# A change to a kernel

A Trainium2 kernel in raw Bass for eight cores. Each change is traced through the code before it is run; then its result is given, and at the end why.

## The inputs

From the reference program:

~~~python
kernel_name = 'mk_recurrent_d1_jaxref_2048_cbf732'
def setup_inputs(seed: int = 0):
    np.random.seed(seed)
    _w = jnp.asarray
    def _L0_attn_setup():
        import jax, jax.numpy as jnp
        import numpy as np
        D_MODEL = 2048
        NHEAD = 16
        LN_EPS = 1e-05
        key = jax.random.key(seed)
        ks = jax.random.split(key, 6)
        scale = 1.0 / np.sqrt(D_MODEL)
        return {'x': jax.random.normal(ks[0], (4, 4096, D_MODEL), dtype=jnp.float32), 'Wq': jax.random.normal(ks[1], (D_MODEL, D_MODEL), dtype=jnp.float32) * scale, 'Wv': jax.random.normal(ks[2], (D_MODEL, D_MODEL), dtype=jnp.float32) * scale, 'Wg': jax.random.normal(ks[3], (D_MODEL, D_MODEL), dtype=jnp.float32) * scale, 'Wo': jax.random.normal(ks[4], (D_MODEL, D_MODEL), dtype=jnp.float32) * scale, 'beta': jnp.full((NHEAD,), -0.2, dtype=jnp.float32), 'ln_g': jnp.ones((D_MODEL,), dtype=jnp.float32), 'ln_b': jnp.zeros((D_MODEL,), dtype=jnp.float32)}
    _L0_attn_in = _L0_attn_setup()
    def _L0_ffn_setup():
        import jax, jax.numpy as jnp
        import numpy as np
        DIM = 2048
        INNER = 4 * DIM
        EPS = 1e-05
        def simple_rms_norm(x):
            d = x.shape[-1]
            n = jnp.linalg.norm(x, axis=-1, keepdims=True)
            return x / jnp.maximum(n, 1e-12) * jnp.sqrt(jnp.asarray(d, x.dtype))
        def activation_quant(x):
            scale = 127.0 / jnp.clip(jnp.max(jnp.abs(x), axis=-1, keepdims=True), EPS)
            return jnp.clip(jnp.round(x * scale), -128, 127) / scale
        def weight_quant(w):
            scale = 1.0 / jnp.clip(jnp.mean(jnp.abs(w)), EPS)
            return jnp.clip(jnp.round(w * scale), -1, 1) / scale
        def ste(x, q):
            return x + jax.lax.stop_gradient(q - x)
        def bitlinear158(x, w):
            xn = simple_rms_norm(x)
            xq = ste(xn, activation_quant(xn))
            wq = ste(w, weight_quant(w))
            return jnp.einsum('bsi,oi->bso', xq, wq)
        key = jax.random.key(seed)
        k1, k2, k3 = jax.random.split(key, 3)
        x = jax.random.normal(k1, (4, 2048, DIM), dtype=jnp.float32)
        w1 = jax.random.normal(k2, (INNER, DIM), dtype=jnp.float32) * DIM ** (-0.5)
        w2 = jax.random.normal(k3, (DIM, INNER), dtype=jnp.float32) * INNER ** (-0.5)
        return {'x': x, 'w1': w1, 'w2': w2}
    _L0_ffn_in = _L0_ffn_setup()
    _d = {
        "L0_attn_x": _L0_attn_in["x"],
        "L0_attn_Wq": _L0_attn_in["Wq"],
        "L0_attn_Wv": _L0_attn_in["Wv"],
        "L0_attn_Wg": _L0_attn_in["Wg"],
        "L0_attn_Wo": _L0_attn_in["Wo"],
        "L0_attn_beta": _L0_attn_in["beta"],
        "L0_attn_ln_g": _L0_attn_in["ln_g"],
        "L0_attn_ln_b": _L0_attn_in["ln_b"],
        "L0_ffn_w1": _L0_ffn_in["w1"],
        "L0_ffn_w2": _L0_ffn_in["w2"],
    }
    _x0 = _d["L0_attn_x"]
    _d["L0_attn_x"] = jax.random.normal(jax.random.fold_in(jax.random.key(seed), 1), (2, 16384, 2048), dtype=_x0.dtype)
    del _x0
    return _d
~~~

## The kernel

This version passes the check below. Parts that the changes do not touch are left out, as marked.

~~~python
import numpy as np
import ml_dtypes
import concourse.bass as bass
import concourse.mybir as mybir
from concourse.bass_utils import run_bass_kernel_spmd
from contextlib import ExitStack
F32 = mybir.dt.float32
BF16 = mybir.dt.bfloat16
FP16 = mybir.dt.float16
FP8 = mybir.dt.float8e4
AF = mybir.ActivationFunctionType
ALU = mybir.AluOpType
AX = mybir.AxisListType
D = 2048
INNER = 8192
NCORE = 8
TOK = 4096
PREF = 12288
NPT = PREF // 128
LN_EPS = 1e-5
SQD = 45.254833995939045
SQI = 90.50966799187809
OFF = 1536.0
MAGIC = 12582912.0
AMIN = 1e-5 * 1e-12 * LN_EPS ** 0.5 / SQD
TWO25, TWO50 = 2.0 ** 25, 2.0 ** 50
Q, GV, GG, GO = 0, 1, 2, 3
NRING = 5
NPF = 11
# ... lines 30 to 32 left out
ORDER = (P1, P2, P6, P5, P7, P4, P3)
SLOT = {P1: 0, P2: 1, P3: 2, P6: 3, P5: 4, P7: 5, P4: 6}
STAGES = ((0, Q), (0, GG), (0, GV), (0, GO), (1, Q), (1, GV), (1, GG), (1, GO))
ABS1 = {(0, GV): 40, (1, Q): 24}
QUANT1 = {(1, Q): 16, (1, GV): 10, (1, GG): 8, (1, GO): 30}
ABS2 = {(1, GV): 16, (1, GG): 16}
NABS2F, DQ = 32, 16
class Tally:
    def __init__(self, sem, table):
        self.sem, self.n, self.table = sem, 0, table
    def up(self, *name, k=1):
        self.n += k
        if name:
            self.table[name] = self.n
        return k
    def mark(self, *name):
        self.table[name] = self.n
    def at(self, *name):
        return self.table.get(name, 1)
def share(total, s, steps=64):
    return range(total * s // steps, total * (s + 1) // steps)
def base_of(table, stage):
    return sum(table.get(k, 0) for k in STAGES[:STAGES.index(stage)])
# ... lines 56 to 66 left out
def q0_steps():
    return [(c, n) for n in range(4) for c in range(4)] + [(c, n) for c in range(4, 16) for n in range(4)]
def steps(hf, st):
    if hf == 0 and st == Q:
        return q0_steps()
    if hf == 0 and st == GV:
        return [(c, 2 * hp + n) for hp in range(2) for c in range(16) for n in range(2)]
    return [(c, n) for c in range(16) for n in range(4)]
def pieces():
    out = []
    for hf, st in STAGES:
        out += [(hf, st, q) for q in range(32 if (hf, st) == (0, GV) else 16)]
    return out
PIECES = pieces()
RING = {p: r for r, p in enumerate(PIECES)}
def piece_at(hf, st, s):
    return RING[hf, st, s // 2 if (hf, st) == (0, GV) else s // 4]
def out_order(hf):
    if hf == 0:
        first = [(o, t) for t8 in (0, 8) for o in (0, 1) for t in range(t8, t8 + 8, 2)]
        return first + [(o, t) for o in (2, 3) for t in range(0, 16, 2)]
    return [(o, t) for o in range(4) for t in range(0, 16, 2)]
def turn_pair(j):
    return 10 + j * 18 // 15
def weight_slots():
    slot, before, held, nxt = [], [], {}, 0
    for r, (hf, st, q) in enumerate(PIECES):
# ... lines 94 to 104 left out
def pair_tiles(g):
    tb, p = divmod(g, 4)
    return 8 * tb + p, 8 * tb + 4 + p
def build():
    tables = {}
    _program(bass.Bass("TRN2", target_bir_lowering=False), tables)
    nc = bass.Bass("TRN2", target_bir_lowering=False)
    _program(nc, tables)
    return nc
def _program(nc, tables):
    def dt(name, shape, dtyp, kind):
        return nc.dram_tensor(name, shape, dtyp, kind=kind).ap()
# ... lines 117 to 134 left out
    with ExitStack() as ctx:
        base = (nc.sbuf_base + 63) // 64 * 64
        spot = [0]
        def at(name, width, dtyp, off):
            return nc.alloc_sbuf_tensor_at(name, [128, width], dtyp, offset=base + off)
        OX, OY, ORING, OZ, OP, OBG, OWP, OSM = 0, 65536, 131072, 151552, 167936, 176128, 192512, 205824
# ... lines 141 to 170 left out
        T1 = [at(f"T1_{p}", 2048, FP16, 14336 * p) for p in range(4)]
        T2 = [at(f"T2_{p}", 2048, FP16, 14336 * p + 4096) for p in range(4)]
        S1 = [at(f"S1_{p}", 1024, FP16, 14336 * p + 8192) for p in range(4)]
        S2 = [at(f"S2_{p}", 1024, FP16, 14336 * p + 10240) for p in range(4)]
        S4 = [at(f"S4_{p}", 1024, FP16, 14336 * p + 12288) for p in range(4)]
        spots = ([57344, 61440] + [OZ + 4096 * i for i in (2, 3, 0, 1)] + [OY + 4096 * i for i in range(5)] + [OP, OP + 4096])
        wf = [at(f"wf{i}", 4096, FP8, spots[i]) for i in range(NW1)]
        u = [at(f"u{i}", 2048, F32, 86016 + 8192 * i) for i in range(4)]
        m1s = [at(f"m1s{i}", 512, F32, 118784 + 2048 * i) for i in range(2)]
        u3s = [at(f"u3s{i}", 512, F32, 122880 + 2048 * i) for i in range(2)]
        u2s = [at(f"u2s{i}", 512, F32, 126976 + 2048 * i) for i in range(4)]
        h = [at(f"h{i}", 2048, BF16, 135168 + 4096 * i) for i in range(3)]
        hsq = at("hsq", 1024, BF16, 147456)
        HM = at("HM", 256, F32, 149504)
        HS = at("HS", 256, F32, 150528)
        R1 = [at(f"R1_{p}", 8192, FP16, 57344 * p) for p in range(2)]
        R2 = [at(f"R2_{p}", 8192, FP16, 57344 * p + 16384) for p in range(2)]
        V1 = [at(f"V1_{p}", 4096, FP16, 57344 * p + 32768) for p in range(2)]
        V2 = [at(f"V2_{p}", 4096, FP16, 57344 * p + 40960) for p in range(2)]
        V4 = [at(f"V4_{p}", 4096, FP16, 57344 * p + 49152) for p in range(2)]
        hs = [at(f"hs{i}", 4096, BF16, 114688 + 8192 * i) for i in range(3)]
        hq = [at(f"hq{i}", 4096, FP16, 114688 + 8192 * i) for i in range(3)]
        wg = [at(f"wg{i}", 4096, FP8, 139264 + 4096 * i) for i in range(NW2)]
        n1s = [at(f"n1s{i}", 512, F32, 172032 + 2048 * i) for i in range(2)]
        n2s = [at(f"n2s{i}", 512, F32, 176128 + 2048 * i) for i in range(2)]
        cb = [at(f"cb{i}", 512, F32, 180224 + 2048 * i) for i in range(8)]
        xres = [at(f"xres{i}", 512, F32, 196608 + 2048 * i) for i in range(3)]
        sin = [at(f"sin{i}", 512, BF16, 202752 + 1024 * i) for i in range(3)]
        def small(name, width, dtyp=F32):
            size = {F32: 4, BF16: 2, FP16: 2}[dtyp]
            t = at(name, width, dtyp, OSM + spot[0])
            spot[0] += (width * size + 31) // 32 * 32
            return t
        idb = small("idb", 128, BF16)
        idh = small("idh", 128, FP16)
        ones = small("ones", 128)
        iota = small("iota", 1)
        onb = small("onb", 128, BF16)
        beta = small("beta", 16)
        lng = small("lng", 16)
        lnb = small("lnb", 16)
        lam = small("lam", 16)
        lnl = small("lnl", 16)
        expb = small("expb", 16)
        carry = small("carry", 16)
        zT = small("zT", 256, BF16)
        absw = small("absw", 128)
        RS = small("RS", 32)
        AM = small("AM", 32)
        VX = small("VX", 32)
        E1 = small("E1", 32)
        AH = small("AH", 32)
        E2 = small("E2", 32)
        fh = small("fh", 96)
        bst = small("bst", 24)
        mv = [small(f"mv{i}", 2) for i in range(2)]
        lx = small("lx", 1)
        aq = small("aq", 2)
        pst = small("pst", 24)
        pmv = [small(f"pmv{i}", 8) for i in range(2)]
        psx = [small(f"psx{i}", 2) for i in range(2)]
        prs = [small(f"prs{i}", 8) for i in range(2)]
        E4 = small("E4", 64)
        L4 = small("L4", 64)
        BASE = [small(f"BASE{i}", 64, BF16) for i in range(2)]
        zsum = small("zsum", 8)
        cons = small("cons", 2)
        wcol = small("wcol", 8)
        assert OSM + spot[0] <= 212800, spot[0]
        ps = [ctx.enter_context(nc.psum_tensor(f"ps{i}", [128, 512], F32)) for i in range(8)]
        psb = [t.bitcast(BF16) for t in ps]
        psh = [t.bitcast(FP16) for t in ps]
        def tally(name):
            return Tally(ctx.enter_context(nc.semaphore(name)), tables.setdefault(name, {}))
        T = tally("t_done")
        V = tally("v_done")
        S = tally("s_done")
        G = tally("g_done")
        CL = tally("consts_loaded")
        XS = [[tally(f"x_loaded{k}_{i}") for i in range(len(xs[k]))] for k in range(2)]
        XQ = [[tally(f"xq_stored{k}_{i}") for i in range(2)] for k in range(2)]
        PF = [tally(f"pref_loaded{i}") for i in range(NPF)]
        BG = [tally(f"bg_loaded{i}") for i in range(2)]
        BF = [tally(f"bg_loaded_f{i}") for i in range(2)]
        RG = [tally(f"ring_loaded{i}") for i in range(NRING + 8)]
        QS = [tally(f"quant_stored{i}") for i in range(2)]
        GS = [tally(f"gate_stored{i}") for i in range(2)]
        GL = [tally(f"gate_loaded{i}") for i in range(8)]
        SS = [tally(f"s_stored{i}") for i in range(4)]
        TL = [tally(f"pair_loaded{i}") for i in range(8)]
        WF = [tally(f"w1_loaded{i}") for i in range(NW1)]
        HD = [tally(f"h_stored{i}") for i in range(3)]
        HL = [tally(f"h_loaded{i}") for i in range(3)]
        WG = [tally(f"w2_loaded{i}") for i in range(NW2)]
        XR = [tally(f"res_loaded{i}") for i in range(3)]
        SI = [tally(f"s_loaded{i}") for i in range(3)]
        OS = [tally(f"out_stored{i}") for i in range(8)]
        OB = ((0, 1), (2, 3), (4, 5), (6, 7))
        XB = ((2, 4), (4, 6))
        def xn_at(c, n):
            return xn[:, 2048 * c + 512 * n:2048 * c + 512 * n + 512]
        def y_at(c, n):
            return y[:, 2048 * c + 512 * n:2048 * c + 512 * n + 512]
        def tok(t, n):
            return t[:, 512 * n:512 * n + 512]
        def col(t, i):
            return t[:, i:i + 1]
        def of(lists, i):
            k = i // 16
            return lists[k][(i - 16 * k) % len(lists[k])]
        def lag(lists, i):
            k = i // 16
            return i - len(lists[k]) if i - 16 * k >= len(lists[k]) else None
        tasks = {}
        order_bg = []
        for hf, st in STAGES:
            for s in range(64):
                for t in weight_tasks(hf, st, s):
                    tasks.setdefault((hf, st, s), []).append((len(order_bg),) + t)
                    order_bg.append(t)
        for d in range(64):
            for t in ([("a", 96 + u) for u in share(NABS2F, d, DQ)] if d < DQ
                      else [("q", 64 + u) for u in share(64, d - DQ, 64 - DQ)]):
                tasks.setdefault(("f1", d), []).append((len(order_bg),) + t)
                order_bg.append(t)
        g_half1 = min(t[0][0] for k, t in tasks.items() if k[0] == 1)
        def bg_loaded(g):
            return (BG if g < tasks[("f1", 0)][0][0] else BF)[g % 2]
        def bg_free(b, g):
            if g >= 2:
                if order_bg[g - 2][0] == "a":
                    b.wait_ge(S.sem, S.at("bg", g - 2))
                else:
                    b.wait_ge(V.sem, V.at("bg", g - 2))
        def units_of(piece):
            return [(QS[j % 2], QS[j % 2].at("u", j)) for j in (8 * piece + 6, 8 * piece + 7)]
        def sync(b):
            def load_x(i):
                k, before = i // 16, lag(xs, i)
                if before is not None:
                    b.wait_ge(V.sem, V.at("xqm", before))
                    b.wait_ge(S.sem, S.at("xnm", before))
                elif k == 1:
                    b.wait_ge(V.sem, V.at("yg", 0, 63))
                t = of(XS, i)
                b.dma_start(out=of(xs, i)[:, :], in_=x_d[128 * i:128 * i + 128, :]).then_inc(t.sem, t.up("x", i, k=16))
            def store_xq(i):
                b.wait_ge(S.sem, S.at("xqe", i, 1))
                t = of(XQ, i)
                b.dma_start(out=xq_d[i], in_=of(xqT, i)[:, :]).then_inc(t.sem, t.up("xq", i, k=16))
            def load_bg(g, unit):
                bg_free(b, g)
                if g < 2:
                    b.wait_ge(T.sem, T.at("pz", NPT // 4 - 1))
                elif g in (g_half1, g_half1 + 1):
                    b.wait_ge(T.sem, T.at("mm", 0, GO, 63))
                b.dma_start(out=bg[g % 2][:, :], in_=w12_d[unit]).then_inc(bg_loaded(g).sem, bg_loaded(g).up("bg", g, k=16))
            def load_pair(g):
                tb, p = divmod(g, 4)
                for k, i in enumerate(pair_tiles(g)):
                    if tb > 0:
                        b.wait_ge(T.sem, T.at("pfree", g - 4))
                    elif k == 0:
                        b.wait_ge(T.sem, T.at("mm", 1, GG, 63))
                    t = of(XQ, i)
                    b.wait_ge(t.sem, t.at("xq", i))
                    dst = (T1, T2)[k][p]
                    b.dma_start(out=dst[:, :], in_=xq_d[i]).then_inc(TL[2 * p + k].sem, TL[2 * p + k].up("t", g, k=16))
            for i in range(3):
                load_x(i)
            for i in range(16):
                if i + 3 < 16:
                    load_x(i + 3)
                store_xq(i)
            for s in range(1, 64, 2):
                k = s // 2 % 2
                b.wait_ge(S.sem, S.at("ev", 0, GG, s))
                b.dma_start(out=g_d[s // 4, :, 1024 * (s // 2 % 2):1024 * (s // 2 % 2) + 1024], in_=gst[k][:, :]
                            ).then_inc(GS[k].sem, GS[k].up("g", s, k=16))
            def load_gate(q):
                c, n = q % 16, q // 16
                if q >= 8:
                    b.wait_ge(V.sem, V.at("yg", 0, q - 8))
                if q == 0:
                    b.wait_ge(T.sem, T.at("pz", NPT // 4 - 1))
                    b.wait_ge(T.sem, T.at("ztr"))
                    for k in range(2):
                        b.wait_ge(GS[k].sem, GS[k].at("g", 61 + 2 * k))
                b.dma_start(out=gl[q % 8][:, :], in_=g_d[c, :, 512 * n:512 * n + 512]
                            ).then_inc(GL[q % 8].sem, GL[q % 8].up("g", q, k=16))
            for hf, st in STAGES:
                for s in range(64):
                    if (hf, st, s) == (1, GO, 8):
                        for g in range(4):
                            load_pair(g)
                    for g, kind, unit in tasks.get((hf, st, s), ()):
                        load_bg(g, unit)
                    if (hf, st) == (0, GV) and s >= 32:
                        load_gate(s - 32)
                if (hf, st) == (0, GV):
                    for q in range(32, 64):
                        load_gate(q)
                    load_x(16)
                    load_x(17)
                    for i in range(16, 32):
                        if i + 2 < 32:
                            load_x(i + 2)
                        store_xq(i)
            def load_w1(w):
                ic, k = (w // 7) % 8, w % 7
                if w >= NW1:
                    b.wait_ge(T.sem, T.at("wfree", w - NW1))
                elif w >= 11:
                    for i in range(4):
                        b.wait_ge(SS[i].sem, SS[i].at("s", 1, 60 + i))
                elif w >= 4:
                    b.wait_ge(T.sem, T.at("mm", 1, GO, 63))
                elif w >= 2:
                    b.wait_ge(T.sem, T.at("blk", RING[1, GO, 8]))
                if w < 56:
                    for t, v in units_of(ic):
                        b.wait_ge(t.sem, v)
                b.dma_start(out=wf[w % NW1][:, :], in_=wq1_d[ic, SLOT[ORDER[k]]]
                            ).then_inc(WF[w % NW1].sem, WF[w % NW1].up("w", w, k=16))
            nw = 0
            for chunk in range(32):
                tb, ic = divmod(chunk, 8)
                while nw < 7 * chunk + 7:
                    if tb > 0 and ic == 0 and nw == 7 * chunk + 6:
                        load_pair(4 * tb)
                        load_pair(4 * tb + 1)
                    load_w1(nw)
                    nw += 1
                if tb > 0 and ic == 0:
                    load_pair(4 * tb + 2)
                    load_pair(4 * tb + 3)
            for j in (126, 127):
                b.wait_ge(QS[j % 2].sem, QS[j % 2].at("u", j))
            def load_h(g):
                blk, q = divmod(g, 8)
                k, pr, half = q // 4, (q // 2) % 2, q % 2
                t = pair_tiles(2 * blk + pr)[k]
                if g >= 3:
                    b.wait_ge(T.sem, T.at("ht", 4 * (g - 3) + 3))
                else:
                    b.wait_ge(V.sem, V.at("hmx", 63, 1, 1))
                    b.wait_ge(S.sem, S.at("sq", 63, 1, 1))
                if g == 2:
                    b.wait_ge(HD[0].sem, HD[0].at("h", 63, 0))
                if q == 0:
                    d = min(63, 16 * ((2 * blk + 1) // 4) + 15)
                    for dd in (d - 1, d):
                        for pp in range(2):
                            i = (2 * dd + pp) % 3
                            b.wait_ge(HD[i].sem, HD[i].at("h", dd, pp))
                b.dma_start(out=hs[g % 3][:, :], in_=h_d[128 * t:128 * t + 128, 4096 * half:4096 * half + 4096]
                            ).then_inc(HL[g % 3].sem, HL[g % 3].up("h", g, k=16))
            def piece_of(tc):
                blk, jj = divmod(tc, 32)
                if jj >= 24:
                    return 56 * blk + (jj - 24) // 2
                return 56 * (blk - 1) + 28 + (8 + jj // 2 if jj < 16 else 24 + (jj - 16) // 2)
            for g in range(3):
                load_h(g)
            follow = {}
            for g in range(11, 64):
                follow.setdefault(piece_of(4 * (g - 3) + 3) + NW2, []).append(g)
            for v in range(8 * 56):
                if v == NW2:
                    for g in range(3, 11):
                        load_h(g)
                if v >= NW2:
                    b.wait_ge(T.sem, T.at("vfree", v - NW2))
                else:
                    b.wait_ge(S.sem, S.at("sq", 63, 1, 1))
                    b.wait_ge(V.sem, V.at("hmx", 63, 1, 1))
                    b.wait_ge(T.sem, T.at(P3, 63, 1))
                    if v == 2:
                        b.wait_ge(V.sem, V.at("hn2"))
                op, k, kp = (v // 28) % 2, (v // 4) % 7, v % 4
                b.dma_start(out=wg[v % NW2][:, :], in_=wq2_d[op, SLOT[ORDER[k]], kp]
                            ).then_inc(WG[v % NW2].sem, WG[v % NW2].up("w", v, k=16))
                for g in follow.get(v, ()):
                    load_h(g)
            for q in range(8):
                b.wait_ge(OS[q].sem, OS[q].at("o", 120 + q))
        def pool(b):
            def load_w(r):
                hf, st, piece = PIECES[r]
                if wprev[r] is not None:
                    b.wait_ge(T.sem, T.at("blk", wprev[r]))
                elif r >= NRING and hf == 0:
                    b.wait_ge(S.sem, S.at("abs", 39))
                elif r >= NRING:
                    b.wait_ge(V.sem, V.at("yg", 1, 63))
                b.dma_start(out=wr[wslot[r]][:, :], in_=W_d[st][piece % 16]
                            ).then_inc(RG[wslot[r]].sem, RG[wslot[r]].up("w", r, k=16))
            def load_pref(i):
                if i >= NPF:
                    b.wait_ge(T.sem, T.at("pt", i - NPF))
                b.dma_start(out=pf[i % NPF][:, :], in_=xp_d[PREF - 128 * i - 128:PREF - 128 * i, :]
                            ).then_inc(PF[i % NPF].sem, PF[i % NPF].up("p", i, k=16))
            def store_unit(j):
                b.wait_ge(V.sem, V.at("unit", j))
                if j < 64:
                    ic, kt = divmod(j, 8)
                    dst = wq1_d[ic, :, :, 512 * kt:512 * kt + 512]
                else:
                    op, kt = divmod(j - 64, 32)
                    dst = wq2_d[op, :, kt // 8, :, 512 * (kt % 8):512 * (kt % 8) + 512]
                b.dma_start(out=dst.rearrange("s p f -> p s f"), in_=wst[j % 2][:, :].rearrange("p (s f) -> p s f", s=7)
                            ).then_inc(QS[j % 2].sem, QS[j % 2].up("u", j, k=16))
            def store_units(hf, st, s):
                for g, kind, unit in tasks.get((hf, st, s), ()):
                    if kind == "q":
                        store_unit(unit)
            def subtract_mean(q):
                c, n = q % 16, q // 16
                b.wait_ge(V.sem, V.at("ymean", 0, n))
                if q >= 2:
                    b.wait_ge(V.sem, V.at("nrm2", 0, q - 2))
                b.wait_ge(V.sem, V.at("yb", 0, c, n))
                b.tensor_tensor(nrm0[q % 2][:, :], y_at(c, n), tok(sumy, n), ALU.subtract).then_inc(G.sem, G.up("nrm1", 0, q))
            for r in range(NRING):
                load_w(r)
            for i in range(NPF):
                load_pref(i)
            nxt = NRING
            for blk in range(32):
                if blk >= 5:
                    for i in range(4 * (blk - 5) + NPF, min(NPT, 4 * (blk - 5) + NPF + 4)):
                        load_pref(i)
                load_w(nxt)
                nxt += 1
            for hf, st in STAGES[2:]:
                for s, (c, n) in enumerate(steps(hf, st)):
                    r_now = piece_at(hf, st, s)
                    if (hf, st) == (0, GV) and s >= 37:
                        subtract_mean(s - 37)
                    if st == GV and c > 0:
                        b.wait_ge(S.sem, S.at("ysq", hf, s))
                        b.wait_ge(G.sem, G.n)
                        b.tensor_tensor(tok(sumq, n), tok(sumq, n), sqt[s % 2][:, :], ALU.add
                                        ).then_inc(G.sem, G.up("sumq", hf, s))
                    if st != GO:
                        limit = r_now + NRING if s % (2 if (hf, st) == (0, GV) else 4) == 0 else 0
                    else:
                        limit = RING[hf, GO, 0] + {0: 9, 15 + 8 * (hf == 0): 13, 31: 16, 47: 19}.get(s, 0)
                    while nxt < min(len(PIECES), limit):
                        load_w(nxt)
                        nxt += 1
                    if hf == 1 and s > 0:
                        store_units(hf, st, s - 1)
                if (hf, st) == (0, GV):
                    for q in range(27, 64):
                        if q == 30:
                            while nxt < RING[0, GO, 9]:
                                load_w(nxt)
                                nxt += 1
                        subtract_mean(q)
                if hf == 1:
                    store_units(hf, st, 63)
            def load_bg(g, unit):
                bg_free(b, g)
                b.dma_start(out=bg[g % 2][:, :], in_=w12_d[unit]).then_inc(bg_loaded(g).sem, bg_loaded(g).up("bg", g, k=16))
            def store_h(d, pr):
                tb, ic, p = d // 16, (d // 2) % 8, 2 * (d % 2) + pr
                i = (2 * d + pr) % 3
                b.wait_ge(S.sem, S.at("h", d, pr, 1))
                for k, t in enumerate(pair_tiles(4 * tb + p)):
                    dst = h_d[128 * t:128 * t + 128, :].rearrange("p (a f) -> p a f", a=2)[:, :, 512 * ic:512 * ic + 512]
                    b.dma_start(out=dst, in_=h[i][:, 1024 * k:1024 * k + 1024].rearrange("p (a f) -> p a f", a=2)
                                ).then_inc(HD[i].sem, HD[i].up("h", d, pr, k=16))
            for d in range(64):
                for g, kind, unit in tasks[("f1", d)]:
                    load_bg(g, unit)
                if d > 0:
                    store_h(d - 1, 0)
                    store_h(d - 1, 1)
                    for g, kind, unit in tasks[("f1", d - 1)]:
                        if kind == "q":
                            store_unit(unit)
            store_h(63, 0)
            store_h(63, 1)
            for g, kind, unit in tasks[("f1", 63)]:
                store_unit(unit)
            def ask(f):
                t, c0 = fin_place(f)
                i = f % 3
                if f >= 3:
                    b.wait_ge(V.sem, V.at("out", f - 3))
                else:
                    for j in (126, 127):
                        b.wait_ge(QS[j % 2].sem, QS[j % 2].at("u", j))
                for k in range(4):
                    b.wait_ge(SS[k].sem, SS[k].n)
                b.dma_start(out=xres[i][:, :], in_=x_d[128 * t:128 * t + 128, c0:c0 + 512]
                            ).then_inc(XR[i].sem, XR[i].up("x", f, k=16))
                b.dma_start(out=sin[i][:, :], in_=s_d[128 * t:128 * t + 128, c0:c0 + 512]
                            ).then_inc(SI[i].sem, SI[i].up("s", f, k=16))
            for f in range(3):
                ask(f)
            for f in range(128):
                t, c0 = fin_place(f)
                q = f % 8
                b.wait_ge(V.sem, V.at("out", f))
                if f + 3 < 128:
                    ask(f + 3)
                b.dma_start(out=out_d[128 * t:128 * t + 128, c0:c0 + 512], in_=cb[q][:, :]
                            ).then_inc(OS[q].sem, OS[q].up("o", f, k=16))
        def fin_place(f):
            seg, q = divmod(f, 8)
            blk, op = divmod(seg, 2)
            which, pr = divmod(q, 2)
            tiles = pair_tiles(2 * blk + pr)
            second, right = ((0, 0), (1, 1), (1, 0), (0, 1))[which]
            return tiles[second], 1024 * right + 512 * op
        def make_sums(b, own):
            def sums(g):
                p = g % 4
                if g >= 4:
                    b.wait_ge(T.sem, T.at("pfree", g - 4))
                for k in range(2):
                    b.wait_ge(TL[2 * p + k].sem, TL[2 * p + k].at("t", g))
                b.tensor_tensor(S1[p][:, :], T2[p][:, 0:1024], T2[p][:, 1024:2048], ALU.add).then_inc(V.sem, V.up("S1", g))
                own()
                b.tensor_tensor(S2[p][:, :], S1[p][:, :], T1[p][:, 0:1024], ALU.subtract).then_inc(V.sem, V.up("S2", g))
                b.tensor_tensor(T2[p][:, 0:1024], T1[p][:, 0:1024], T2[p][:, 0:1024], ALU.subtract).then_inc(V.sem, V.up("S3", g))
                own()
                b.tensor_tensor(S4[p][:, :], T1[p][:, 1024:2048], S2[p][:, :], ALU.subtract).then_inc(V.sem, V.up("S4", g))
            return sums
        def vector(b):
            def own():
                b.wait_ge(V.sem, V.n)
            sums = make_sums(b, own)
            b.memset(ones[:, :], 1.0).then_inc(V.sem, V.up())
            b.memset(cons[:, 0:1], LN_EPS).then_inc(V.sem, V.up())
            b.memset(cons[:, 1:2], MAGIC).then_inc(V.sem, V.up("init"))
            def x_tile(i):
                x, m = of(xs, i), mv[i % 2]
                t = of(XS, i)
                b.wait_ge(t.sem, t.at("x", i))
                own()
                for k in range(4):
                    b.bn_stats(bst[:, 6 * k:6 * k + 6], x[:, 512 * k:512 * k + 512]).then_inc(V.sem, V.up())
                if i >= 2:
                    b.wait_ge(S.sem, S.at("xrs", i - 2))
                own()
                b.bn_aggr(m[:, 0:2], bst[:, :]).then_inc(V.sem, V.up("xvar", i))
                own()
                b.tensor_scalar(x[:, :], x[:, :], m[:, 0:1], None, ALU.subtract).then_inc(V.sem, V.up("xc", i))
                b.tensor_copy(col(VX, i), m[:, 1:2]).then_inc(V.sem, V.up())
                own()
                b.reduce_max(col(AM, i), x[:, :], AX.X, apply_absolute_value=True).then_inc(V.sem, V.up())
                own()
                b.tensor_scalar(aq[:, 0:1], col(AM, i), AMIN, 1.0 / 127.0, ALU.max, ALU.mult).then_inc(V.sem, V.up())
                own()
                b.reciprocal(aq[:, 1:2], aq[:, 0:1]).then_inc(V.sem, V.up())
                before = lag(xqm, i)
                if before is not None:
                    b.wait_ge(T.sem, T.at("xqt", before, 1))
                own()
                b.tensor_scalar(of(xqm, i)[:, :], x[:, :], aq[:, 1:2], OFF, ALU.mult, ALU.add).then_inc(V.sem, V.up("xqm", i))
            def x_scales():
                n2, nr = fh[:, 0:32], fh[:, 32:64]
                own()
                b.tensor_scalar(n2, VX[:, :], LN_EPS, None, ALU.add).then_inc(V.sem, V.up())
                own()
                b.reciprocal(n2, n2).then_inc(V.sem, V.up())
                own()
                b.scalar_tensor_tensor(n2, VX[:, :], float(D), n2, ALU.mult, ALU.mult).then_inc(V.sem, V.up())
                own()
                b.tensor_scalar(n2, n2, 1e-34, None, ALU.max).then_inc(V.sem, V.up("xn2"))
                b.wait_ge(S.sem, S.at("xnrm"))
                b.reciprocal(E1[:, :], nr).then_inc(V.sem, V.up())
                own()
                b.scalar_tensor_tensor(E1[:, :], n2, 0.5, E1[:, :], ALU.mult, ALU.mult).then_inc(V.sem, V.up())
                own()
                b.scalar_tensor_tensor(nr, nr, 0.5, E1[:, :], ALU.mult, ALU.add).then_inc(V.sem, V.up())
                own()
                b.tensor_scalar(nr, nr, 1e-12, None, ALU.max).then_inc(V.sem, V.up())
                own()
                b.reciprocal(nr, nr).then_inc(V.sem, V.up())
                b.tensor_tensor(E1[:, :], AM[:, :], RS[:, :], ALU.mult).then_inc(V.sem, V.up())
                own()
                b.scalar_tensor_tensor(E1[:, :], nr, SQD, E1[:, :], ALU.mult, ALU.mult).then_inc(V.sem, V.up())
                own()
                b.tensor_scalar(E1[:, :], E1[:, :], 1e-5, 1.0 / 127.0, ALU.max, ALU.mult).then_inc(V.sem, V.up())
            def pref_group(g):
                p = g % 2
                if g >= 2:
                    b.wait_ge(S.sem, S.at("prs", g - 2))
                for jj in range(3):
                    i = 4 * g + jj
                    b.wait_ge(PF[i % NPF].sem, PF[i % NPF].at("p", i))
                    own()
                    for k in range(4):
                        b.bn_stats(pst[:, 6 * k:6 * k + 6], pf[i % NPF][:, 512 * k:512 * k + 512]).then_inc(V.sem, V.up())
                    own()
                    b.bn_aggr(pmv[p][:, 2 * jj:2 * jj + 2], pst[:, :]).then_inc(V.sem, V.up())
                b.wait_ge(S.sem, S.at("psum", g))
                b.tensor_scalar(pmv[p][:, 6:7], psx[p][:, 0:1], -1.0, None, ALU.mult).then_inc(V.sem, V.up())
                own()
                b.scalar_tensor_tensor(pmv[p][:, 7:8], pmv[p][:, 6:7], psx[p][:, 0:1], psx[p][:, 1:2], ALU.mult, ALU.add
                                       ).then_inc(V.sem, V.up("pvar", g))
                if g >= 2:
                    b.wait_ge(T.sem, T.at("pz", g - 2))
                b.wait_ge(S.sem, S.at("prs", g))
                for jj in range(4):
                    b.tensor_scalar(BASE[p][:, 16 * jj:16 * jj + 16], E4[:, 16 * jj:16 * jj + 16], prs[p][:, 4 + jj:5 + jj],
                                    None, ALU.mult).then_inc(V.sem, V.up("base", g))
                own()
                b.tensor_tensor(E4[:, :], E4[:, :], L4[:, :], ALU.mult).then_inc(V.sem, V.up())
            for i in range(3):
                x_tile(i)
            b.wait_ge(CL.sem, CL.at("all"))
            b.wait_ge(S.sem, S.at("lnl"))
            b.tensor_scalar(lnl[:, :], lnl[:, :], -1e4, None, ALU.max).then_inc(V.sem, V.up())
            own()
            b.tensor_scalar(expb[:, :], lnl[:, :], iota[:, 0:1], None, ALU.mult).then_inc(V.sem, V.up())
            for jj in range(4):
                own()
                b.scalar_tensor_tensor(E4[:, 16 * jj:16 * jj + 16], lnl[:, :], float(128 * jj), expb[:, :], ALU.mult, ALU.add
                                       ).then_inc(V.sem, V.up("e4"))
            for i in range(3, 16):
                x_tile(i)
            b.wait_ge(S.sem, S.at("l4"))
            for g in range(24):
                pref_group(g)
            b.wait_ge(T.sem, T.at("pz", 23))
            for k in range(4):
                own()
                b.reduce_sum(zsum[0:16, k:k + 1], ps[4 + k][0:16, :], AX.X).then_inc(V.sem, V.up())
            own()
            b.reduce_sum(zsum[0:16, 4:5], zsum[0:16, 0:4], AX.X).then_inc(V.sem, V.up())
            own()
            b.tensor_scalar(zsum[0:16, 4:5], zsum[0:16, 4:5], 1.0 / D, None, ALU.mult).then_inc(V.sem, V.up())
            own()
            for k in range(4):
                b.tensor_scalar(zb[0:16, 512 * k:512 * k + 512], ps[4 + k][0:16, :], zsum[0:16, 4:5], None, ALU.subtract
                                ).then_inc(V.sem, V.up("zb"))
            b.wait_ge(T.sem, T.at("ztr"))
            b.tensor_copy(zT[:, :], ps[7][:, 0:256]).then_inc(V.sem, V.up("zT"))
            def unit(g, j):
                w = wst[j % 2]
# ... lines 716 to 738 left out
            def units(key):
                for g, kind, j in tasks.get(key, ()):
                    if kind == "q":
                        unit(g, j)
            def weight_mean(k):
                b.wait_ge(S.sem, S.at("abs", 64 * k + 63))
                own()
                b.reduce_sum(wcol[:, k:k + 1], absw[:, 64 * k:64 * k + 64], AX.X).then_inc(V.sem, V.up("wtot", k))
                b.wait_ge(T.sem, T.at("wtot", k))
                own()
                b.tensor_scalar(wcol[:, 2 + k:3 + k], ps[6 + k][:, 0:1], 1.0 / (INNER * D), 1e-5, ALU.mult, ALU.max
                                ).then_inc(V.sem, V.up())
                own()
                b.reciprocal(wcol[:, 4 + k:5 + k], wcol[:, 2 + k:3 + k]).then_inc(V.sem, V.up("wmean", k))
            def mean_of(hf, n):
                b.wait_ge(T.sem, T.at("ysum", hf, n))
                if n == 0 or (hf == 0 and n == 2):
                    own()
                b.tensor_scalar(tok(sumy, n), ps[4 + n][:, :], 1.0 / D, None, ALU.mult).then_inc(V.sem, V.up("ymean", hf, n))
            def var_of(hf, n):
                b.wait_ge(T.sem, T.at("ymsq", hf, n))
                own()
                b.tensor_tensor(tok(sumq, n), tok(sumy, n), tok(sumy, n), ALU.mult).then_inc(V.sem, V.up())
                own()
                b.scalar_tensor_tensor(tok(sumq, n), ps[4 + n][:, :], 1.0 / D, tok(sumq, n),
                                       ALU.mult, ALU.subtract).then_inc(V.sem, V.up())
                own()
                b.tensor_scalar(tok(sumq, n), tok(sumq, n), 0.0, None, ALU.max).then_inc(V.sem, V.up("yvar", hf, n))
            def scan(hf, s, c, n):
                b.wait_ge(T.sem, T.at("mm", hf, GV, s))
                b.wait_ge(S.sem, S.at("ev", hf, GG if hf == 0 else Q, 63))
                if hf == 1 and s < 2:
                    for i in range(4):
                        b.wait_ge(SS[i].sem, SS[i].at("s", 0, 60 + i))
                first = n == 0 or (hf == 0 and n == 2)
                own()
                b.tensor_tensor_scan(St[s % 2][:, :], lam[:, c:c + 1].broadcast_to([128, 512]), ps[s % 4][:, :],
# ... lines 776 to 779 left out
                V.mark("yb", hf, c, n)
                if n == 3 or (hf == 0 and n == 1):
                    b.tensor_copy(carry[:, c:c + 1], St[s % 2][:, 511:512]).then_inc(V.sem, V.up())
            def gated0(q):
# ... lines 784 to 793 left out
                if c == 15:
                    V.mark("ygn", 0, n)
            blocks = iter(range(64))
            for s, (c, n) in enumerate(steps(0, GV)):
                if n == 0:
                    b.wait_ge(T.sem, T.at("carry", c))
# ... lines 800 to 808 left out
                elif s >= 38 and (s - 38) % 4 < 3:
                    gated0(next(blocks))
            mean_of(0, 2)
            mean_of(0, 3)
            for q in blocks:
                if q == 32:
                    var_of(0, 2)
# ... lines 816 to 823 left out
            for s in range(64):
                units((1, Q, s))
            for s, (c, n) in enumerate(steps(1, GV)):
                scan(1, s, c, n)
                units((1, GV, s))
            for n in range(4):
                mean_of(1, n)
# ... lines 831 to 833 left out
            def gated(s):
                c1, n1 = divmod(s, 4)
                b.wait_ge(S.sem, S.at("ev", 1, GG, s))
                b.wait_ge(V.sem, V.at("nrm2", 1, s))
                b.scalar_tensor_tensor(y_at(c1, n1), nrmt[s % 2][:, :], lnb[:, c1:c1 + 1], gate[s % 4][:, :],
                                       ALU.add, ALU.mult).then_inc(V.sem, V.up("yg", 1, s))
                if c1 == 15:
                    V.mark("ygn", 1, n1)
# ... lines 842 to 857 left out
            def add_max(d, pr):
                tb, ic, p = d // 16, (d // 2) % 8, 2 * (d % 2) + pr
                i = (2 * d + pr) % 3
                for k, t in enumerate(pair_tiles(4 * tb + p)):
                    b.wait_ge(S.sem, S.at("h", d, pr, k))
                    b.reduce_max(col(HM, 8 * t + ic), h[i][:, 1024 * k:1024 * k + 1024], AX.X, apply_absolute_value=True
                                 ).then_inc(V.sem, V.up("hmx", d, pr, k))
            def c11(d, pr):
                if d >= 2:
                    b.wait_ge(S.sem, S.at("h", d - 2, pr, 1))
                b.wait_ge(T.sem, T.at(P2, d, pr))
                b.wait_ge(S.sem, S.at("m1s", d, pr))
                b.tensor_tensor(u[2 * (d % 2) + pr][:, 0:512], ps[6 + pr][:, :], m1s[pr][:, :], ALU.add
                                ).then_inc(V.sem, V.up("c11", d, pr))
# ... lines 872 to 931 left out
            def quantise(blk, q):
                g = 8 * blk + q
                k, pr, half = q // 4, (q // 2) % 2, q % 2
                t = pair_tiles(2 * blk + pr)[k]
                b.wait_ge(HL[g % 3].sem, HL[g % 3].at("h", g))
                b.tensor_scalar(hq[g % 3][:, :], hs[g % 3][:, :], col(AH, t), OFF, ALU.mult, ALU.add
                                ).then_inc(V.sem, V.up("hq", g))
            def turned(blk, k, jj):
                pr, kt = jj // 8, 8 * (jj % 8)
                tc = 32 * blk + 16 * k + jj
                b.wait_ge(T.sem, T.at("ht", tc))
                dst = (R1, R2)[k][pr]
                b.tensor_scalar(dst[:, 128 * kt:128 * kt + 1024], psh[6 + tc % 2][:, :], -OFF, None, ALU.add
                                ).then_inc(V.sem, V.up("he", tc))
            def sum12(blk, pr):
                own()
                b.tensor_tensor(V1[pr][:, :], R2[pr][:, 0:4096], R2[pr][:, 4096:8192], ALU.add).then_inc(V.sem, V.up("s1", blk, pr))
                own()
                b.tensor_tensor(V2[pr][:, :], V1[pr][:, :], R1[pr][:, 0:4096], ALU.subtract).then_inc(V.sem, V.up("s2", blk, pr))
            def sum34(blk, pr):
                b.wait_ge(V.sem, V.at("s2", blk, pr))
                b.tensor_tensor(R2[pr][:, 0:4096], R1[pr][:, 0:4096], R2[pr][:, 0:4096], ALU.subtract
                                ).then_inc(V.sem, V.up("s3", blk, pr))
                b.tensor_tensor(V4[pr][:, :], R1[pr][:, 4096:8192], V2[pr][:, :], ALU.subtract
                                ).then_inc(V.sem, V.up("s4", blk, pr))
            def finish(f):
                q, i = f % 8, f % 3
                b.wait_ge(S.sem, S.at("silu", f))
                b.wait_ge(SI[i].sem, SI[i].at("s", f))
                b.tensor_tensor(cb[q][:, :], cb[q][:, :], sin[i][:, :], ALU.mult).then_inc(V.sem, V.up("fm", f))
                b.wait_ge(XR[i].sem, XR[i].at("x", f))
                b.wait_ge(V.sem, V.at("fm", f))
                b.tensor_tensor(cb[q][:, :], cb[q][:, :], xres[i][:, :], ALU.add).then_inc(V.sem, V.up("out", f))
            def cb_free(q, seg):
                if seg > 0:
                    b.wait_ge(OS[q].sem, OS[q].at("o", 8 * (seg - 1) + q))
# ... lines 968 to 1019 left out
        def scalar(b):
            def own():
                b.wait_ge(S.sem, S.n)
# ... lines 1023 to 1043 left out
            def x_turned(i):
                t0 = 128 * (i % 16)
                for hb in range(2):
                    b.wait_ge(T.sem, T.at("xnt", i, hb))
                    dst = xn[:, 16384 * hb:16384 * hb + 16384].rearrange("p (c t) -> p c t", c=8)[:, :, t0:t0 + 128]
                    b.activation(dst, psb[XB[i // 16][0] + hb][:, :].rearrange("p (c t) -> p c t", c=8), AF.Copy
                                 ).then_inc(S.sem, S.up("xne", i, hb))
            def xq_turned(i):
                t = of(xqT, i)
                before = lag(xqT, i)
                if before is not None:
                    b.wait_ge(of(XQ, i).sem, of(XQ, i).at("xq", before))
                for hb in range(2):
                    b.wait_ge(T.sem, T.at("xqt", i, hb))
                    b.activation(t[:, 1024 * hb:1024 * hb + 1024], psh[XB[i // 16][1] + hb][:, :], AF.Copy, bias=-OFF
                                 ).then_inc(S.sem, S.up("xqe", i, hb))
# ... lines 1060 to 1070 left out
            def pref_rs(g):
                p = g % 2
                b.wait_ge(V.sem, V.at("pvar", g))
                if g >= 2:
                    b.wait_ge(V.sem, V.at("base", g - 2))
                b.activation(prs[p][:, 0:4], pmv[p][:, 1:8:2], AF.Ln, bias=eps).then_inc(S.sem, S.up())
                own()
                b.activation(prs[p][:, 4:8], prs[p][:, 0:4], AF.Exp, scale=-0.5).then_inc(S.sem, S.up("prs", g))
# ... lines 1079 to 1149 left out
            def square(hf, s, c, n):
                b.wait_ge(V.sem, V.at("y", hf, s))
                if s >= 2 and hf == 0 and steps(0, GV)[s - 2][0] > 0:
                    b.wait_ge(G.sem, G.at("sumq", 0, s - 2))
                elif s >= 6 and hf == 1:
# ... lines 1155 to 1163 left out
            def inverse_std(hf, lo, hi, *name):
                own()
                b.activation(sumq[:, lo:hi], sumq[:, lo:hi], AF.Ln, bias=eps).then_inc(S.sem, S.up())
                own()
                b.activation(sumq[:, lo:hi], sumq[:, lo:hi], AF.Exp, scale=-0.5).then_inc(S.sem, S.up(*name))
            for s, (c, n) in enumerate(steps(0, GV)):
                square(0, s, c, n)
                weights((0, GV, s))
                if s == 36:
                    b.wait_ge(V.sem, V.at("yvar", 0, 1))
# ... lines 1174 to 1191 left out
            for s, (c, n) in enumerate(steps(1, Q)):
                evac(1, Q, s, c, n, s % 6)
                weights((1, Q, s))
            for s, (c, n) in enumerate(steps(1, GV)):
                if s < 2:
                    for i in range(4):
                        b.wait_ge(SS[i].sem, SS[i].at("s", 0, 60 + i))
                square(1, s, c, n)
                weights((1, GV, s))
            for s, (c, n) in enumerate(steps(1, GG)):
                evac(1, GG, s, c, n, s % 4)
# ... lines 1203 to 1209 left out
            def m1(d, pr):
                b.wait_ge(T.sem, T.at(P1, d, pr))
                if d > 0:
                    b.wait_ge(V.sem, V.at("c11", d - 1, pr))
                b.activation(m1s[pr][:, :], ps[2 * (d % 2) + pr][:, :], AF.Copy).then_inc(S.sem, S.up("m1s", d, pr))
            def e1_of(d, pr, k):
                tb, p = d // 16, 2 * (d % 2) + pr
                return col(E1, pair_tiles(4 * tb + p)[k])
# ... lines 1218 to 1260 left out
            def silu(f, src):
                q = f % 8
                t, c0 = fin_place(f)
                if src is not cb[q] and f >= 8:
                    b.wait_ge(OS[q].sem, OS[q].at("o", f - 8))
                b.activation(cb[q][:, :], src[:, :], AF.Silu, scale=col(E2, t)).then_inc(S.sem, S.up("silu", f))
            def turned(blk, k, jj):
                pr, kt = jj // 8, 8 * (jj % 8)
                tc = 32 * blk + 16 * k + jj
                b.wait_ge(T.sem, T.at("ht", tc))
                dst = (R1, R2)[k][pr]
                b.activation(dst[:, 128 * kt:128 * kt + 1024], psh[6 + tc % 2][:, :], AF.Copy, bias=-OFF
                             ).then_inc(S.sem, S.up("he", tc))
# ... lines 1274 to 1313 left out
        def tensor(b):
# ... lines 1315 to 1351 left out
            def project(hf, st, s, c, n, bank):
# ... lines 1353 to 1359 left out
                mm.then_inc(T.sem, T.up("mm", hf, st, s))
                if n == 3 or (hf == 0 and st == GV and n == 1):
                    T.mark("blk", r)
            def sum_y(hf, s):
                c, n = steps(hf, GV)[s]
                b.wait_ge(V.sem, V.at("y", hf, s))
                b.matmul(ps[4 + n][:, :], onb[:, :], y_at(c, n), start=(c == 0), stop=(c == 15), skip_group_check=True
                         ).then_inc(T.sem, T.up("ysum", hf, n))
            def sum_squares(hf, n):
                b.wait_ge(V.sem, V.at("ymean", hf, n))
                b.wait_ge(G.sem, G.at("sumq", hf, {0: {0: 30, 1: 31, 2: 62, 3: 63}, 1: {0: 60, 1: 61, 2: 62, 3: 63}}[hf][n]))
                b.matmul(ps[4 + n][:, :], ones[:, :], tok(sumq, n), start=True, stop=True).then_inc(T.sem, T.up("ymsq", hf, n))
# ... lines 1372 to 1403 left out
            b.wait_ge(V.sem, V.at("zT"))
            for s, (c, n) in enumerate(steps(0, GV)):
                r = piece_at(0, GV, s)
                if s >= 4:
                    b.wait_ge(V.sem, V.at("scan", 0, s - 4))
                else:
                    b.wait_ge(S.sem, S.at("ev", 0, GG, 60 + s))
                if n == 0:
# ... lines 1412 to 1417 left out
                    mm.then_inc(T.sem, T.up("carry", c))
                project(0, GV, s, c, n, s % 4)
                if s >= 3:
                    sum_y(0, s - 3)
# ... lines 1422 to 1426 left out
            def output_pair(hf, P):
# ... lines 1428 to 1434 left out
                else:
                    b.wait_ge(S.sem, S.at("ev", 1, GG, 63))
                if o == 0 or (hf == 0 and P < 16):
                    b.wait_ge(V.sem, V.at("ygn", hf, t0 // 4))
                for dg in range(4):
# ... lines 1440 to 1465 left out
            for s, (c, n) in enumerate(steps(1, Q)):
# ... lines 1467 to 1472 left out
                if s == 36:
                    b.wait_ge(S.sem, S.at("xqe", 31, 1))
                    b.wait_ge(V.sem, V.at("wtot", 0))
                    b.matmul(ps[6][:, 0:1], ones[:, :], wcol[:, 0:1], start=True, stop=True
                             ).then_inc(T.sem, T.up("wtot", 0))
            for s, (c, n) in enumerate(steps(1, GV)):
                if s >= 4:
                    b.wait_ge(V.sem, V.at("scan", 1, s - 4))
                else:
                    b.wait_ge(S.sem, S.at("ev", 1, Q, 60 + s))
                project(1, GV, s, c, n, s % 4)
                if s >= 6:
                    sum_y(1, s - 6)
# ... lines 1486 to 1499 left out
            def operand(k, p, kt):
                t, k0 = {P1: (T1, 0), P2: (T1, 1024), P6: (S2, 0), P5: (S1, 0), P7: (T2, 0), P4: (T2, 1024), P3: (S4, 0)}[k]
                return t[p][:, k0 + 128 * kt:k0 + 128 * kt + 128]
# ... lines 1503 to 1581 left out
            def operand2(k, pr, kt):
                t, k0 = {P1: (R1, 0), P2: (R1, 4096), P6: (V2, 0), P5: (V1, 0), P7: (R2, 0), P4: (R2, 4096), P3: (V4, 0)}[k]
                return t[pr][:, k0 + 128 * kt:k0 + 128 * kt + 128]
# ... lines 1585 to 1641 left out
            def _(b):
                sync(b)
            @block.gpsimd
            def _(b):
                pool(b)
            @block.vector
            def _(b):
                vector(b)
            @block.scalar
            def _(b):
                scalar(b)
            @block.tensor
            def _(b):
                tensor(b)
def _blocks(W):
    K, M = W.shape
    return np.ascontiguousarray(W.reshape(K // 128, 128, M // 128, 128).transpose(2, 1, 0, 3).reshape(M // 128, 128, K))
def _units(WT):
    K, M = WT.shape
    a = WT.reshape(2, K // 256, 128, 2, M // 1024, 512)
    a = np.stack([a[0, :, :, 1], a[0, :, :, 0], a[1, :, :, 0], a[1, :, :, 1]], axis=0)
    return np.ascontiguousarray(a.transpose(3, 1, 2, 0, 4).reshape((M // 1024) * (K // 256), 128, 2048))
# ... lines 1664 to 1686 left out
def kernel(**inputs):
    nc = build()
    in_maps = make_in_maps(inputs)
    res = run_bass_kernel_spmd(nc, in_maps, core_ids=list(range(NCORE)))
    out = np.empty((2, 16384, D), dtype=np.float32)
    for k in range(NCORE):
        o = np.asarray(res.results[k]["out"])
        out[k // 4, TOK * (k % 4):TOK * (k % 4) + TOK] = o
    return out
~~~

## The check

Each version is built for the chip and then run in the instruction-level simulator with its race detector on. The run must end, and the outputs must be finite and agree with the reference within bounds. A version can fail by a data race, a semaphore race, a deadlock, NaN or inf, wrong values, a read of memory that it has not written, or a refusal by the build. The simulator fills memory that was never written with NaN and refuses most reads of bytes that still belong to an earlier tile.

## Change 1, to the kernel above

~~~diff
--- before.py
+++ after.py
@@ -502,11 +502,12 @@
                         load_pref(i)
                 load_w(nxt)
                 nxt += 1
+            blocks = iter(range(64))
             for hf, st in STAGES[2:]:
                 for s, (c, n) in enumerate(steps(hf, st)):
                     r_now = piece_at(hf, st, s)
-                    if (hf, st) == (0, GV) and s >= 37:
-                        subtract_mean(s - 37)
+                    if (hf, st) == (0, GV) and s >= 37 and (s - 37) % 4 < 3:
+                        subtract_mean(next(blocks))
                     if st == GV and c > 0:
                         b.wait_ge(S.sem, S.at("ysq", hf, s))
                         b.wait_ge(G.sem, G.n)
@@ -522,7 +523,7 @@
                     if hf == 1 and s > 0:
                         store_units(hf, st, s - 1)
                 if (hf, st) == (0, GV):
-                    for q in range(27, 64):
+                    for q in blocks:
                         if q == 30:
                             while nxt < RING[0, GO, 9]:
                                 load_w(nxt)
~~~

### Trace

1. Hunks.
 - Hunk 1 adds `blocks = iter(range(64))` in `pool`, ahead of the stage loop.
 - Hunk 2 replaces `subtract_mean(s - 37)` at every (0, GV) step from 37 by `next(blocks)` on three steps of four. It touches `nrm0[q % 2]`, semaphore G, and the waits on V.
 - Hunk 3 makes the tail loop run over what remains, instead of `range(27, 64)`.

2. Count of blocks. With j = s - 37, j runs 0..26. The skipped values are 3, 7, 11, 15, 19, 23, so 21 calls occur and q = j - j//4. First trips: s = 37, 38, 39 give q = 0, 1, 2; s = 41 gives q = 3. Middle: s = 49 (j = 12) gives q = 9. Last: s = 61, 62, 63 give q = 18, 19, 20. The tail takes 21..63, so each q occurs once, in order, and `if q == 30` is still reached.

3. Do the G counts still match? Waiters name `G.at("nrm1", ...)` or `G.at("sumq", ...)`, and `build()` runs the program once to fill the tables. The counts move with the new order. `b.wait_ge(G.sem, G.n)` still precedes each `sumq` add. This closes.

4. Is `nrm0[q % 2]` rewritten too early? `b.wait_ge(V.sem, V.at("nrm2", 0, q - 2))` stands inside `subtract_mean` and is unchanged. The operands stay in SBUF and the engine stays gpsimd, so legality is unaffected. Each y block is covered by its `yb` wait, and `sumy` by `ymean`. No new access is unordered.

5. Does the later subtraction close a cycle of waits? Each q now comes after more `sumq` adds. The subtraction at step 37 + j follows the add of step 36 + j, which has `b.wait_ge(S.sem, S.at("ysq", hf, s))`. On scalar, `square(0, s, c, n)` is followed by `weights((0, GV, s))`, so the square of step 36 + j is issued after `weights` of step 35 + j. That queue is strict FIFO by the Trainium skill's tensor engine page, and a blocked wait holds what follows it.

6. What does `weights` of step s' need? Its "a" tasks read `bg[g % 2]`, loaded by sync's `load_bg(g, unit)` at step s' of (0, GV). Before reaching step s', sync has passed `load_gate(s' - 33)`, which from q = 8 on waits for `V.at("yg", 0, q - 8)`, here yg(s' - 41). With s' = 35 + j that is yg(j - 6).

7. Who makes yg(q)? Vector's `gated0(q)`, fed by `nrm0` through nrm1(q). Its body is partly left out, but gpsimd's `nrm2` handshake and the 64 blocks taken in order show the pairing. So nrm1(q) must not depend on yg(q). Before the change, j = q at each step and the need was yg(q - 6), six behind. Now q = j - j//4, so the slack is 6 - j//4.
 - j = 0: slack 6.
 - j = 12: q = 9 needs yg(6), slack 3.
 - j = 22: q = 17 needs yg(16), slack 1.
 - j = 24: q = 18 needs yg(18), slack 0.

8. Is there a task at step 59, the s' for j = 24? `ABS1` gives 40 units to (0, GV). `share(40, 59)` is range(2360//64, 2400//64) = range(36, 37), one unit. `weight_tasks` is left out, but `share` with its 64 steps and pool's wait on `S.at("abs", 39)` fit this spread. Under it, sync reaches this `load_bg` only after step 58's `load_gate(26)`, which waits for yg(18).

9. The ring, written out:
 - gpsimd step 61, subtraction 18, sits behind the add of step 60, which waits for ysq(60).
 - Scalar's square of step 60 sits behind `weights` of step 59, which needs the bg load of step 59.
 - Sync's load sits behind `load_gate(26)`, which waits for yg(0, 18).
 - Vector's `gated0(18)` at step 62 needs nrm1(18), which is gpsimd's subtraction 18.

 No member can move, whatever the timing.

10. Can another route produce yg(18) earlier? Vector calls `gated0(next(blocks))` only in order, and its q = 18 has no other producer of `nrm0[0]`. Sync's queue holds the only `load_bg` for this stage; pool's own `load_bg` serves `("f1", d)`. The ring therefore stays closed.

11. Remaining place: the tail's `load_w` at q = 30 now follows nine subtractions instead of three. Those need vector blocks up to 28 and no GO weight in the printed lines, so nothing further appears there.

12. Forecast: no data race shows, and the values would be unchanged if the run ended. The ring of step 9 is met on every schedule, provided the left-out task spread and the wait in `weights` are as the constants imply. A deadlock is expected among gpsimd, scalar, sync and vector near step 60 of (0, GV).

Verdict before the run: it deadlocks (chance of passing: 14 in 100).

### Result

The version deadlocked.

~~~text
DeadlockException: Deadlock detected!
simulate(): machine quiescent with 5 timeline(s) still parked — deadlock:
  Core 0: SP waits for DVE, DVE waits for PL, PL waits for ACT, ACT waits for SP.
  Core 0: SP is stuck at I-513 (EventSemaphore, just before kernel.py:359): v_done (Sem101) is 941 and must be >= 943. DVE I-7568 (TensorScalarPtr, kernel.py:788) would add 1, but comes 2 instructions after I-7566, where DVE is stuck; 3158 more instructions would add to it.
  Core 0: DVE is stuck at I-7566 (EventSemaphore, just before kernel.py:788): g_done (Sem103) is 74 and must be >= 76. PL I-3210 (TensorTensor, kernel.py:514) would add 1, but comes 2 instructions after I-3208, where PL is stuck; 109 more instructions would add to it.
  Core 0: PL is stuck at I-3208 (EventSemaphore, just before kernel.py:514): s_done (Sem102) is 441 and must be >= 443. ACT I-15863 (Activation, kernel.py:1118) would add 1, but comes 1 instruction after I-15862, where ACT is stuck; 2133 more instructions would add to it.
  Core 0: ACT is stuck at I-15862 (EventSemaphore, just before kernel.py:1118): bg_loaded0 (Sem125) is 288 and must be >= 304. SP I-516 (DMACopy, kernel.py:327) would add 16, but comes 3 instructions after I-513, where SP is stuck; 61 more instructions would add to it.
  Core 0: PE is stuck at I-26129 (EventSemaphore, just before kernel.py:1367): v_done (Sem101) is 941 and must be >= 945. DVE I-7568 (TensorScalarPtr, kernel.py:788) would add 1, but comes 2 instructions after I-7566, where DVE is stuck; 3158 more instructions would add to it.
~~~

## Why change 1 failed

Another version passed the same check. Against the failing version:

~~~diff
--- before.py
+++ after.py
@@ -358,6 +358,7 @@
                         b.wait_ge(GS[k].sem, GS[k].at("g", 61 + 2 * k))
                 b.dma_start(out=gl[q % 8][:, :], in_=g_d[c, :, 512 * n:512 * n + 512]
                             ).then_inc(GL[q % 8].sem, GL[q % 8].up("g", q, k=16))
+            blocks = iter(range(64))
             for hf, st in STAGES:
                 for s in range(64):
                     if (hf, st, s) == (1, GO, 8):
@@ -365,10 +366,10 @@
                             load_pair(g)
                     for g, kind, unit in tasks.get((hf, st, s), ()):
                         load_bg(g, unit)
-                    if (hf, st) == (0, GV) and s >= 32:
-                        load_gate(s - 32)
+                    if (hf, st) == (0, GV) and (32 <= s < 40 or s >= 40 and s % 4 < 3):
+                        load_gate(next(blocks))
                 if (hf, st) == (0, GV):
-                    for q in range(32, 64):
+                    for q in blocks:
                         load_gate(q)
                     load_x(16)
                     load_x(17)
~~~

The rule comes from the code: each queue holds later instructions behind a blocked wait, and four such waits close a ring. The message gives the counts.

Pool's `G` is 74: 56 `sumq` adds (30 in the first half, steps 34 to 59) plus 18 subtractions, q = 0 to 17. Vector needs 76, so it waits for subtraction 18, now at step 61, behind step 60's add. That add waits for `S.at("ysq", hf, s)`, 443 against 441. Scalar's square 60 sits behind the `weights` of step 59, whose load is the 19th on `bg_loaded0` (288, needs 304). Sync issues that load only after `load_gate(26)`, which waits for yg(18): 943 against 941. Vector makes yg(18) after subtraction 18.

Before the change, subtraction 18 stood at step 55, so the ring was open.

The repair's `load_gate(next(blocks))` with `s >= 40 and s % 4 < 3` reaches q = 22 by step 58, needing yg(14), whose subtraction stands at step 55. That removes the ring and is a cure.

A chip would hang as well, since these waits cannot be met; the Trainium skill's page on debugging hangs names unsatisfiable semaphore waits as a cause (not run).

The trace in hindsight. The forecast was right, and by the right ring. Steps 7 to 9 decided it: slack 6 - j//4 reaches zero at j = 24, with q = 18, step 59's load and `load_gate(26)`; every one of these matches the message's counts.

Step 11 is false in "Those need vector blocks up to 28": the last of the nine, subtraction 29, waits for nrm2 of block 27.

Step 5 is false in "Each q now comes after more `sumq` adds": q = 0 to 2 keep steps 37 to 39, and q = 27 to 63 stay in the tail behind every add of the stage. Only q = 3 to 26 come later, and q = 18 is among them.

Step 7 rested on the left-out body of `gated0`, and step 8 on the left-out `weight_tasks`. The result settles both: vector stops at line 788, inside `gated0`, on the count of subtraction 18, and 288 = 18 × 16 makes the missing load g = 36, the 19th on the even buffer, as `share(40, 59)` gave.

To carry over. When one queue's share of a pipelined loop is slowed, recompute for each later trip which result every other queue's look-ahead wait demands, and check whether the slack falls to zero before the loop ends.
